# A change to a kernel

A Trainium2 kernel in raw Bass. Each change is traced through the code before it is run; then its result is given, and at the end why.

## The inputs

The reference program's inputs, by name, type and shape:

~~~text
L0_attn_hidden_states: float32 [2, 2048, 256]
L0_attn_Wq: float32 [256, 256]
L0_attn_bq: float32 [256]
L0_attn_Wqa: float32 [256, 16]
L0_attn_bqa: float32 [16]
L0_attn_Wk: float32 [256, 256]
L0_attn_bk: float32 [256]
L0_attn_Wka: float32 [256, 16]
L0_attn_bka: float32 [16]
L0_attn_Wt: float32 [256, 256]
L0_attn_bt: float32 [256]
L0_ffn_norm_weight: float32 [256]
L0_ffn_router_w: float32 [8, 256]
L0_ffn_sw1: float32 [256, 1024]
L0_ffn_sb1: float32 [1024]
L0_ffn_sw2: float32 [1024, 256]
L0_ffn_sb2: float32 [256]
L0_ffn_ew1: float32 [8, 256, 1024]
L0_ffn_eb1: float32 [8, 1024]
L0_ffn_ew2: float32 [8, 1024, 256]
L0_ffn_eb2: float32 [8, 256]
~~~

## The kernel

This version passes the check below. Parts that the changes do not touch are left out, as marked.

~~~python
from contextlib import ExitStack
import numpy as np
import concourse.bass as bass
from concourse import mybir
ALU = mybir.AluOpType
# ... lines 6 to 11 stand in the diff
P = 128
D, KD = 256, 2
H, MH = 1024, 8
E = 8
NH = 16
B, S = 2, 2048
T = B * S
NT = T // P
# ... lines 20 to 28 stand in the diff
ROW_B, ROW_C, ROW_END = 4 * NA * P, (4 * NA + 2 * NBT) * P, UNITS * P
SH = NT // 4
SA = 5
SZ = SH - SA
FIND = 2
CW = 72
NP = 2 * NT
PAIRS = 8
MAXU = T // P
W2 = KD * H
EPS_LN, EPS_RMS, EPS_W = 1e-5, 1e-8, 1e-6
SCALE = float(D // NH) ** -0.5
C_ID, C_TRI, C_ONE = 0, P, 2 * P
# ... lines 42 to 48 left out
C_LANE = C_CUM + 3 * E
C_TILE = C_LANE + P
# ... lines 51 to 66 stand in the diff
            return ctx.enter_context(nc.sbuf_tensor(name, shape, dt))
        def ps(name, shape):
            return ctx.enter_context(nc.psum_tensor(name, shape, F32))
        def sem(name):
            return ctx.enter_context(nc.semaphore(name))
        zs = nc.dram_tensor("token_in", [T, D], F32).ap()
        ys = nc.dram_tensor("token_out", [2 * T, D], F32).ap()
        x_sb = sb("x_sb", [P, NT, D])
# ... lines 75 to 77 left out
        cst = sb("cst", [P, C_ALL])
# ... lines 79 to 100 left out
        eid = sb("eid", [P, SLOTS], I32)
        pos = sb("pos", [P, 2, NT], U32)
# ... lines 103 to 108 stand in the diff
        b1 = sb("b1", [P, 2, MH])
# ... lines 110 to 116 stand in the diff
        flat = fold[:].rearrange("p a b k d -> p (a b k d)")
        prob = flat[:, 0:B * 512].rearrange("p (b n) -> p b n", b=B)
        route = flat.rearrange("p (r n) -> p r n", r=8)
        pr, pr2, ra, oh1, oh2, oh = (route[:, i, :].rearrange("p (t e) -> p t e", e=E) for i in range(6))
# ... lines 121 to 128 left out
        with ExitStack() as early:
            z_sb = early.enter_context(nc.sbuf_tensor("z_sb", [P, NT, D], F32))
            att = early.enter_context(nc.sbuf_tensor("att", [P, A_ALL], F32))
# ... lines 132 to 134 left out
            ssum, sdif, sm2, mean, var, vare, rstd, nmr = (
                early.enter_context(nc.sbuf_tensor(name, [P, NT], F32))
                for name in ("ssum", "sdif", "sm2", "mean", "var", "vare", "rstd", "nmr"))
            gk = early.enter_context(nc.sbuf_tensor("gk", [P, KD, B, 32], F32))
            pool_sb = early.enter_context(nc.sbuf_tensor("pool_sb", [P, B, KD, NH], F32))
        xhl = sb("xhl", [P, KD, 2, 512], F32R)
        hid = sb("hid", [P, 4, 512])
        hhi = sb("hhi", [P, MH * 512], F32R)
# ... lines 143 to 152 stand in the diff
        ident = cst[:, C_ID:C_ID + P]
        tri = cst[:, C_TRI:C_TRI + P]
        ones = cst[:, C_ONE:C_ONE + P]
        iota = cst[:, C_IOTA:C_IOTA + NT * E].rearrange("p (t e) -> p t e", e=E)
# ... lines 157 to 176 left out
        x_rows = x.rearrange("b (t p) d -> p (b t) d", p=P)
# ... lines 178 to 180 left out
        lanes = cst[:, C_LANE:C_LANE + P].rearrange("p (o j) -> p o j", o=1)
        tiles = cst[:, C_TILE:C_TILE + NP].rearrange("p (n o) -> p n o", o=1)
        C_POOL, C_HEAD = 0, D
# ... lines 184 to 191 stand in the diff
        w_hi = [sem("w1_hi"), sem("w2_hi")]
        w_lo = [sem("w1_lo"), sem("w2_lo")]
        xhi_ready, xlo_ready = sem("xhi_ready"), sem("xlo_ready")
        hhi_ready, hlo_ready, rank_read = sem("hhi_ready"), sem("hlo_ready"), sem("rank_read")
        xin_loaded = [sem("xin_loaded0"), sem("xin_loaded1")]
        z_stored = [sem(f"z_stored{i}") for i in range(4)]
        unit_hot_ready, lane_hot_ready, value_hot_ready = sem("unit_hot_ready"), sem("lane_hot_ready"), sem("value_hot_ready")
        found_ps = sem("found_ps")
        y_stored = [sem(f"y_stored{r}") for r in range(4)]
        idx_ready = sem("idx_ready")
# ... lines 202 to 208 stand in the diff
        def by_batch(name):
            return [sem(f"{name}{b}") for b in range(B)]
# ... lines 211 to 217 left out
        proj_ps, x1_ready = sem("proj_ps"), sem("x1_ready")
        var2_ready, zscale_ready = sem("var2_ready"), sem("zscale_ready")
        z_even, z_odd, zT_ps, zT_ready = sem("z_even"), sem("z_odd"), sem("zT_ps"), sem("zT_ready")
        nmr2_ready = sem("nmr2_ready")
        logits_sb, lgT_ps = sem("logits_sb"), sem("lgT_ps")
        logits_ps, el_ready, onehot_ready = sem("logits_ps"), sem("el_ready"), sem("onehot_ready")
        rank_ps, routed = sem("rank_ps"), sem("routed")
        up_ps, hid_ready, down_done, out_done = sem("up_ps"), sem("hid_ready"), sem("down_done"), sem("out_done")
        blkT_ps = sem("blkT_ps")
        combined_half = sem("combined_half")
        token_rows = [sem(f"token_rows{r}") for r in range(RING)]
        combined, out_stored = sem("combined"), sem("out_stored")
        kinds = "S" * SA + PATTERN + "S" * SZ
        NG = len(kinds)
        nrow = [ROWS[k] for k in kinds]
# ... lines 233 to 236 left out
        Q0 = [sum(nrow[:g]) for g in range(NG + 1)]
        use = [min(max(g - SA + 1, 0), SLOTS + 1) for g in range(NG)]
        nth = [kinds[:g].count(kinds[g]) for g in range(NG)]
        late_w1 = [g > 0 and kinds[g - 1] + kinds[g] == "CA" for g in range(NG)]
# ... lines 241 to 263 stand in the diff
            def matrix(u, h, e):
                if u >= 1:
                    sp.wait_ge(w_lo[h], u)
                src = wpack[e] if isinstance(e, int) else wpack[bass.ds(e, 1)].rearrange("a p n -> (a p) n")
                sp.dma_start(raw[:, h, :], src[:, h * W2:(h + 1) * W2]).then_inc(raw_loaded[h], 16)
            def biases(u, e):
# ... lines 270 to 273 left out
                sp.dma_start(b1[:, u % 2, :], one).then_inc(b_loaded[u % 2], 16)
                sp.dma_start(b2[:, u % 2, :], two.to_broadcast([P, D])).then_inc(b_loaded[u % 2], 16)
# ... lines 276 to 278 left out
            sp.dma_start(b2s[:, :], b2pack[E:E + 1, :].to_broadcast([P, D])).then_inc(bias_loaded, 16)
            for c in range(NC):
                sp.wait_ge(z_even, 2 * (c + 1))
                sp.wait_ge(z_odd, 2 * (c + 1))
                sp.dma_start(zs_rows[:, c * CH:(c + 1) * CH, :],
                             z_sb[:, c * CH:(c + 1) * CH, :]).then_inc(z_stored[c // 2], 16)
            def store_rows(n):
                t = 2 * n
                sp.wait_ge(combined, 2 * n + 2)
                if t >= 4 * SA:
                    sp.wait_ge(out_done, Q0[SA + SLOTS] + t - 4 * SA + 2)
                sp.dma_start(out_rows[:, t:t + 2, :], x_sb[:, t:t + 2, :]).then_inc(out_stored, 16)
            def expert_id(j):
                return sp.value_load(eid[0:1, slot_of[j]:slot_of[j] + 1], min_val=0, max_val=E - 1)
            sp.wait_ge(routed, 1)
# ... lines 294 to 299 left out
            for j in range(SLOTS):
# ... lines 301 to 305 left out
                sp.wait_ge(out_done, Q0[g])
                biases(u + 1, e)
                e = after
            for r in range(4):
                sp.wait_ge(y_stored[r], 16 * len(range(r, QX, 4)))
            sp.wait_ge(w_lo[1], SLOTS + 2)
            for n in range(NT // 2):
                if n >= RING:
                    sp.wait_ge(combined, 2 * (n - RING) + 2)
                for k in range(2):
                    sp.dma_start(ring[n % RING][:, k, :, :], ys_rows[k][:, 2 * n:2 * n + 2, :]).then_inc(token_rows[n % RING], 16)
# ... lines 317 to 320 left out
            sp.wait_ge(out_stored, 16 * NT // 2)
        @block.gpsimd
        def _(pool):
            nc.gpsimd.memset(half[:], -0.5).then_inc(pool_step, 1)
            pool.wait_ge(pool_step, 1)
            for i, (a, z) in enumerate(GRP):
                pool.wait_ge(var_ready, i + 1)
                nc.gpsimd.tensor_tensor(rstd[:, a:z], vare[:, a:z], half[:, 0:z - a], ALU.pow).then_inc(rstd_ready, 1)
            for i, (a, z) in enumerate(ZGRP):
                pool.wait_ge(var2_ready, i + 1)
                nc.gpsimd.tensor_tensor(zscale[:, a:z], vare[:, a:z], half[:, 0:z - a], ALU.pow).then_inc(zscale_ready, 1)
# ... lines 332 to 338 left out
            def scatter(j, q):
                n = Q0[SA + j] - Q0[SA] + q
                y = unit_of[j] + q
                pool.wait_ge(out_done, Q0[SA + j] + q + 1)
# ... lines 343 to 352 left out
            for j in range(SLOTS):
# ... lines 354 to 356 left out
                for q in range(nrow[SA + j]):
                    scatter(j, q)
        @block.tensor
# ... lines 360 to 367 stand in the diff
                    for k in range(KD):
                        last = nc.tensor.transpose(psT[:, q % 2, k * 256 + tt * P:k * 256 + (tt + 1) * P],
# ... lines 370 to 376 stand in the diff
                           start=(n == 0), stop=(n == KD - 1))
# ... lines 378 to 419 left out
            def pool_rows(b, r):
# ... lines 421 to 425 left out
                mm(psD[:, b, C_SUM:C_SUM + P], sel, small[:, b, 5:6].to_broadcast([P, P]), start=True, stop=True).then_inc(pooled_ps[b], 1)
            def turn_pooled(b, r):
# ... lines 428 to 430 left out
                                               pooled[:, b, k * P:(k + 1) * P], ident)
# ... lines 432 to 437 stand in the diff
                        last = mm(psD[:, b, C_HEAD + n * P:C_HEAD + (n + 1) * P], wmat[:, k, n * P:(n + 1) * P],
# ... lines 439 to 450 left out
            def project(q):
                before = [p for p in range(q) if proj_bank[p] == proj_bank[q]]
                if before:
                    pe.wait_ge(x1_ready, before[-1] + 1)
                b = 2 * q // (NT // B)
                if q % (NT // 4) == 0:
                    pe.wait_ge(m_ready[b], 1)
                pair = psU[:, proj_bank[q], :].rearrange("p (t n) -> p t n", t=2)
                for tt in range(2):
                    t = 2 * q + tt
                    for k in range(KD):
                        mm(pair[:, tt, :], xT[:, t // 4, k, t % 4 * P:(t % 4 + 1) * P], mt[:, b, k, :],
                           start=(tt == 0 and k == 0), stop=False)
                if q % (NT // 4) == 0:
                    pe.wait_ge(crow_ready[b], 1)
                last = mm(pair, one2[:, :], cpair[:, b:b + 1, :].to_broadcast([2, 2, D]), start=False, stop=True)
                last.then_inc(proj_ps, 1)
            def turn_z(q):
                pe.wait_ge(z_even, q + 1)
                pe.wait_ge(z_odd, q + 1)
                if q >= 2:
                    pe.wait_ge(zT_ready, q - 1)
                for tt in range(2):
                    for k in range(KD):
                        last = nc.tensor.transpose(psT[:, q % 2, k * 256 + tt * P:k * 256 + (tt + 1) * P],
                                                   z_sb[:, 2 * q + tt, k * P:(k + 1) * P], ident)
                last.then_inc(zT_ps, 1)
            def router(b):
                pe.wait_ge(zT_ready, (b + 1) * NT // 4)
                pe.wait_ge(rw_ready, 1)
                for k in range(KD):
                    for g in range(4):
                        n = 4 * b + g
                        last = mm(psD[32 * g:32 * g + 32, b, :], rwT[:, k, :], xT[:, n, k, :],
                                  start=(k == 0), stop=(k == KD - 1))
# ... lines 486 to 494 stand in the diff
                    pe.wait_ge(idx_ready, 1)
                for q in range(nrow[SA + j]):
# ... lines 497 to 499 left out
            def find(i):
                pe.wait_ge(lane_hot_ready, i + 1)
                pe.wait_ge(value_hot_ready, i + 1)
                for n in range(PAIRS):
                    last = mm(psT[:, 0, 0:2 * CW], lane_hot[:, i % 2, n, :],
                              value_hot[i % 2][:, n].rearrange("p s c -> p (s c)"),
                              start=(i == 0 and n == 0), stop=(i == NP // PAIRS - 1 and n == PAIRS - 1))
                last.then_inc(found_ps, 1)
# ... lines 508 to 522 left out
            def turn_hidden(g):
                for j in range(2):
                    n = G0[g] + 2 + j
                    pe.wait_ge(hid_ready, n - 1)
                    for i in range(4):
                        last = nc.tensor.transpose(psU[:, n % 4, i * P:(i + 1) * P], hid[:, (n - 2) % 4, i * P:(i + 1) * P], ident)
                    last.then_inc(up_ps, 1)
            def up(g, slot, groups=None):
                pe.wait_ge(xhi_ready, g + 1)
                rows, per = nrow[g] * P, 4 // nrow[g]
                for j in groups or range(2 * nrow[g]):
                    n = G0[g] + j
                    if n >= 4:
                        pe.wait_ge(hid_ready, n - 3)
                    for i in range(per):
                        acc = psU[:, n % 4, i * rows:(i + 1) * rows]
                        cols = [slice(k * H + (j * per + i) * P, k * H + (j * per + i + 1) * P) for k in range(KD)]
                        for k in range(KD):
                            mm(acc, whi[slot][:, cols[k]], xhl[:, k, 0, 0:rows], start=(k == 0), stop=False)
                        for k in range(KD):
                            mm(acc, wlo[slot][:, cols[k]], xhl[:, k, 0, 0:rows], start=False, stop=False)
                        if j == 0 and i == 0:
                            pe.wait_ge(xlo_ready, g + 1)
                        for k in range(KD):
                            last = mm(acc, whi[slot][:, cols[k]], xhl[:, k, 1, 0:rows], start=False, stop=(k == KD - 1))
                    last.then_inc(up_ps, 1)
            def down(g, slot):
                rows = nrow[g] * P
                for q in range(nrow[g]):
# ... lines 552 to 555 left out
                    late = kinds[g] == "S" and g > SA and q == 0
                    if q == nrow[g] - 1 and kinds[g + 1:g + 2] == "C":
# ... lines 558 to 564 stand in the diff
                        part = slice(c * rows + q * P, c * rows + (q + 1) * P)
                        mm(acc, hhi[:, part], wpair[slot][:, :, c * D:(c + 1) * D], start=(c == 0), stop=False)
                    def rest(c):
                        if q == 0 and c * rows % 512 == 0:
                            pe.wait_ge(hlo_ready, L0[g] + c * rows // 512 + 1)
                        part = slice(c * rows + q * P, c * rows + (q + 1) * P)
                        return mm(acc[:, 1, :], hlo[:, part], whi[slot][:, c * D:(c + 1) * D], start=False, stop=(c == MH - 1))
                    first = MH - 1 if late else 4 if kinds[g] == "C" else MH
# ... lines 573 to 578 stand in the diff
                        high(c)
                    for c in range(early, MH):
                        last = rest(c)
                    last.then_inc(down_done, 1)
# ... lines 583 to 591 stand in the diff
            fold_query()
# ... lines 593 to 650 left out
            turn_z(5)
            project(11)
            turn_z(6)
# ... lines 654 to 675 stand in the diff
            pe.wait_ge(zT_ready, NT // 2)
            for r in range(2):
                pe.wait_ge(logits_sb, r + 1)
                for i in range(4):
                    last = nc.tensor.transpose(psT[:, r, i * P:(i + 1) * P], lgT[:, r, i * P:(i + 1) * P], ident)
# ... lines 681 to 696 stand in the diff
        def _(act):
            copy = ACT.Copy
            def rows_out(q):
                act.wait_ge(xnT_ps, q + 1)
                nc.scalar.activation(xT[:, q // 2, :, q % 2 * 256:(q % 2 + 1) * 256],
                                     psT[:, q % 2, :].rearrange("p (k n) -> p k n", k=KD),
# ... lines 703 to 709 stand in the diff
                act.wait_ge(nmr2_ready, i + 1)
                for t in range(ZGRP[i][0] + 1, ZGRP[i][1], 2):
                    nc.scalar.activation(z_sb[:, t, :], x_sb[:, t, :], ACT.Identity, bias=nmr[:, t:t + 1],
                                         scale=zscale[:, t:t + 1]).then_inc(z_odd, 1)
            def split_hi(h, u, slot):
                act.wait_ge(raw_loaded[h], 16 * (u + 1))
                for half in (slice(0, W2 // 2), slice(W2 // 2, W2)):
                    nc.scalar.activation(whi[slot][:, half], raw[:, h, half], copy).then_inc(w_hi[h], 1)
# ... lines 718 to 721 left out
            def probs_out(b, r):
                act.wait_ge(probT_ps[b], r + 1)
                nc.scalar.activation(eT[:, b].rearrange("p i g h -> p (i g h)"), psU[:, 2 + b, :],
                                     copy).then_inc(probT_ready[b], 1)
# ... lines 726 to 729 left out
            def mix_out(b):
                act.wait_ge(m_ps[b], 1)
                nc.scalar.activation(mt[:, b].rearrange("p k n -> p (k n)"), psU[:, b, :], copy).then_inc(m_ready[b], 1)
            def z_out(q):
                act.wait_ge(zT_ps, q + 1)
                for k in range(KD):
                    last = nc.scalar.activation(xT[:, q // 2, k, q % 2 * 256:(q % 2 + 1) * 256], psT[:, q % 2, k * 256:(k + 1) * 256],
                                                copy, scale=nw[:, k:k + 1])
                last.then_inc(zT_ready, 1)
            def logits_out(r):
                act.wait_ge(logits_ps, r + 1)
                nc.scalar.activation(lgT[:, r, :], psD[:, r, :], copy).then_inc(logits_sb, 1)
            def turned_hi(g):
                rows = nrow[g] * P
# ... lines 744 to 758 left out
            def z_outs(first, end):
                for q in range(first, end):
                    z_out(q)
# ... lines 762 to 790 left out
            z_out(2)
            mix_out(1)
# ... lines 793 to 803 stand in the diff
                act.wait_ge(up_ps, n + 1)
                if n >= 4:
                    act.wait_ge(hlo_ready, lows_before[n - 4] + 1)
                if kinds[g] == "C" and j < 2:
                    nc.scalar.activation(hid[:, n % 4, :], psU[:, n % 4, :], copy).then_inc(hid_ready, 1)
                    return
                for i in range(per):
                    m = (j - 2 if kinds[g] == "C" else j) * per + i
# ... lines 812 to 818 stand in the diff
            def hidden(g):
# ... lines 820 to 840 stand in the diff
                nc.scalar.activation(
                    pr[:, r * 16:(r + 1) * 16, :].rearrange("p (g i) e -> p i g e", g=4),
                    psT[:, r, :].rearrange("p (i g e) -> p i g e", i=4, g=4)[:, :, :, 0:E],
# ... lines 844 to 847 left out
            for g in range(NG):
# ... lines 849 to 861 left out
                if g == FIND + 1:
                    row_values(6)
                    row_values(7)
                    act.wait_ge(found_ps, NP // PAIRS)
                if g == 0:
                    act.wait_ge(rank_ps, 1)
                    nc.scalar.activation(posm[:], psT[:, 1, 0:NT * E].rearrange("p (t e) -> p e t", e=E), copy)
                    nc.scalar.activation(tot[:], psT[:, 1, NT * E:2 * NT * E].rearrange("p (t e) -> p e t", e=E),
                                         copy).then_inc(rank_read, 1)
                if g + 1 < NG and use[g + 1] > use[g]:
# ... lines 872 to 875 left out
                    else:
                        act.wait_ge(down_done, Q0[g])
# ... lines 878 to 882 left out
        def _(dve):
# ... lines 884 to 889 left out
            def moments(a, z, rms, ready):
                st = stats[:, a:z, :]
                V.tensor_tensor(ssum[:, a:z], st[:, :, 1], st[:, :, 4], ALU.add)
# ... lines 893 to 910 stand in the diff
                a, z = GRP[i]
                link(stats_of(z // CH - 1))
                moments(a, z, False, var_ready)
            def offsets(i):
                a, z = GRP[i]
                dve.wait_ge(rstd_ready, i + 1)
# ... lines 917 to 923 stand in the diff
                dve.wait_ge(fold_ps, 1)
# ... lines 925 to 935 left out
            def row_max(b, r):
                dve.wait_ge(score_ps[b], r + 1)
                V.tensor_reduce(small[:, b, 1:2], psU[:, b, :], X, ALU.max).then_inc(rowmax_ready[b], 1)
# ... lines 939 to 976 left out
            def folded_key(b):
                dve.wait_ge(key_ps[b], 1)
                V.tensor_copy(bk_[:, b], psD[:, b, C_FOLD:C_FOLD + KD * P].rearrange("p (k h) -> p k h", k=KD)[:, :, 0:32])
# ... lines 980 to 985 stand in the diff
                for n in range(KD):
# ... lines 987 to 995 left out
            def add_rows(q):
                dve.wait_ge(proj_ps, q + 1)
                pair = x_sb[:, 2 * q:2 * q + 2, :]
                V.tensor_tensor(pair, psU[:, 2 * (q % 2) if q < NT // 4 else q % 4, :]
                                .rearrange("p (t n) -> p t n", t=2), pair, ALU.add).then_inc(x1_ready, 1)
                dve.wait_ge(x1_ready, q + 1)
                for t in (2 * q, 2 * q + 1):
                    last = V.bn_stats(stats[:, t, :], x_sb[:, t, :])
                return last
            def second_moments(i):
                a, z = ZGRP[i]
                link(add_rows(z // 2 - 1))
                moments(a, z, True, var2_ready)
            def z_rows_even(i):
                dve.wait_ge(zscale_ready, i + 1)
# ... lines 1011 to 1019 stand in the diff
                for k in range(KD):
                    if kinds[g] == "S":
                        last = V.tensor_tensor(xhl[:, k, 1, :], xT[:, nth[g], k, :], xhl[:, k, 0, :].bitcast(F32), ALU.subtract)
                    else:
# ... lines 1024 to 1029 stand in the diff
            offsets(0)
            normalise_even(0, 8)
# ... lines 1032 to 1051 left out
            dve.wait_ge(table_loaded, 16)
# ... lines 1053 to 1091 left out
            add_rows(9)
            first_lo(1, 1)
            add_rows(10)
# ... lines 1095 to 1113 stand in the diff
                for j in range(first, end):
                    low(g, j)
            def hidden(g):
                if late_w1[g]:
                    low(g, 0)
                    whole_half(use[g] + 1, 0)
                    lows(g, 1, 3)
                    whole_half(use[g] + 1, 1)
                    lows(g, 3, 8)
                else:
                    lows(g, 0, 2 * nrow[g])
# ... lines 1125 to 1130 left out
            def out_rows_of(g, q):
                n, u = Q0[g] + q, use[g]
                acc = psD[:, n % 2, :].rearrange("p (s n) -> p s n", s=2)
                if kinds[g] == "S":
                    row = x_sb[:, 4 * nth[g] + q, :]
                    if g > SA:
                        dve.wait_ge(bias_added, NT)
                    dve.wait_ge(down_done, n + 1)
                    V.tensor_tensor(row, acc[:, 0, :], row, ALU.add).then_inc(half_added, 1)
                else:
                    y = n - Q0[SA]
                    row = yo[:, y % 4, :]
                    dve.wait_ge(b_loaded[u % 2], 32 * (u // 2 + 1))
                    dve.wait_ge(down_done, n + 1)
                    if y >= 4:
                        dve.wait_ge(y_stored[y % 4], 16 * (y // 4))
                    V.tensor_tensor(row, acc[:, 0, :], b2[:, u % 2, :], ALU.add).then_inc(half_added, 1)
                dve.wait_ge(half_added, n + 1)
                V.tensor_tensor(row, acc[:, 1, :], row, ALU.add).then_inc(out_done, 1)
# ... lines 1150 to 1156 left out
            def finish(g):
# ... lines 1158 to 1162 left out
                if nrow[g] == 4:
# ... lines 1164 to 1171 left out
                        half_lo(1, u, 1)
                    out_rows_of(g, 2)
# ... lines 1174 to 1181 stand in the diff
                    half_lo(1, u, 1)
                    for q in range(nrow[g]):
                        out_rows_of(g, q)
# ... lines 1185 to 1187 left out
            def shared_bias(i):
                if i == 0:
                    dve.wait_ge(bias_loaded, 16)
                    dve.wait_ge(out_done, 4 * SA)
                for t in range(3 * i, min(NT, 3 * i + 3)):
                    V.tensor_tensor(x_sb[:, t, :], x_sb[:, t, :], b2s[:], ALU.add).then_inc(bias_added, 1)
            def over_e(ap):
                return ap.rearrange("p (t o) -> p t o", o=1).to_broadcast([P, NT, E])
            def line(tensor):
                return tensor[:].rearrange("p t e -> p (t e)")
# ... lines 1198 to 1208 left out
            link(V.reciprocal(line(pr), line(pr)))
            best(pr, 0, oh1)
            lows(0, 4, 8)
# ... lines 1212 to 1218 stand in the diff
            link(V.reciprocal(top[:, 5, :], top[:, 4, :]))
            V.tensor_tensor(top[:, 6, :], top[:, 0, :], top[:, 5, :], ALU.mult)
# ... lines 1221 to 1300 left out
            def hot(i):
                pair = slice(i * PAIRS, (i + 1) * PAIRS)
# ... lines 1303 to 1314 stand in the diff
                row, tile = psT[:, 0, 0:CW], psT[:, 0, CW:2 * CW]
                V.tensor_copy(found[:, 0, :], row)
                link(V.tensor_scalar(found[:, 1, :], row, 0.0, float(2 * T + 1), ALU.is_equal, ALU.mult))
# ... lines 1318 to 1320 left out
                V.tensor_scalar(src[:], dst[:], T - 1, None, ALU.bitwise_and).then_inc(idx_ready, 1)
# ... lines 1322 to 1339 left out
            hidden(2)
            for q in range(4):
                hot(2 + q)
# ... lines 1343 to 1350 stand in the diff
            turned_lo(4)
            out_rows_of(3, 2)
            out_rows_of(3, 3)
# ... lines 1354 to 1359 stand in the diff
                dve.wait_ge(token_rows[r], 32 * (n // RING + 1))
                dve.wait_ge(out_done, Q0[SA + SLOTS] + max(0, 2 * n + 2 - 4 * SA) if summed else 4 * SA)
# ... lines 1362 to 1369 left out
            for g in range(SA + SLOTS, NG):
# ... lines 1371 to 1373 left out
                for q in range(4):
                    if 2 * done > 4 * nth[g] + q:
                        dve.wait_ge(combined, 4 * nth[g] + q + 1)
# ... lines 1377 to 1400 left out
def rows_first(m):
    return np.ascontiguousarray(m.reshape(KD, P, -1).transpose(1, 0, 2).reshape(P, -1))
def kernel(**inputs):
    import concourse.bacc as bacc
    from concourse.bass_utils import run_bass_kernel_spmd
    a = {k: np.asarray(v) for k, v in inputs.items()}
    A, F = "L0_attn_", "L0_ffn_"
# ... lines 1408 to 1418 stand in the diff
    w2 = w2.reshape(E + 1, MH, P, D).transpose(0, 2, 1, 3).reshape(E + 1, P, W2)
    arrays = {
        "x": a[A + "hidden_states"],
# ... lines 1422 to 1438 left out
~~~

## The check

Each version is built for the chip and then run in the instruction-level simulator with its race detector on. The run must end, and the outputs must be finite and agree with the reference within bounds. A version can fail by a data race, a semaphore race, a deadlock, NaN or inf, wrong values, a read of memory that it has not written, or a refusal by the build. The simulator fills memory that was never written with NaN and refuses most reads of bytes that still belong to an earlier tile.

## Change 1, to the kernel above

~~~diff
--- before.py
+++ after.py
@@ -6,6 +6,7 @@
 ACT = mybir.ActivationFunctionType
 F32 = mybir.dt.float32
 F32R = mybir.dt.float32r
+BF16 = mybir.dt.bfloat16
 I32 = mybir.dt.int32
 U32 = mybir.dt.uint32
 X = mybir.AxisListType.X
@@ -20,9 +21,9 @@
 CH = 4
 NC = NT // CH
 GRP = [(0, 8), (8, 16), (16, 24), (24, 32)]
-ZGRP = [(0, 8), (8, 16), (16, 24), (24, 28), (28, 32)]
+ZGRP = [(0, 8), (8, 16), (16, 24), (24, 32)]
 ROWS = {"S": 4, "A": 4, "B": 2, "C": 1}
-PATTERN = "ABACABACABCABACABACABCABABC"
+PATTERN = "BACABBACABACABBACABACACABAC"
 NA, NBT, NCT = (PATTERN.count(k) for k in "ABC")
 SLOTS = NA + NBT + NCT
 UNITS = 4 * NA + 2 * NBT + NCT
@@ -51,16 +52,17 @@
 C_ROW = C_TILE + NP
 C_HILO = C_ROW + 1
 C_ALL = C_HILO + 1
-A_WQ, A_WK, A_WT = 0, KD * D, 2 * KD * D
-A_WQT, A_WKT = 3 * KD * D, 4 * KD * D
-A_WQA = 5 * KD * D
+A_WQT = 0
+A_WQA = KD * D
 A_WKA = A_WQA + KD * 32
 A_BQ = A_WKA + KD * 32
 A_BK = A_BQ + KD
 A_RW = A_BK + KD
 A_BQA = A_RW + KD * 32
 A_BKA = A_BQA + 1
-A_ALL = A_BKA + 1
+A_WQ = A_BKA + 1
+A_WK, A_WT, A_WKT = A_WQ + KD * D, A_WQ + 2 * KD * D, A_WQ + 3 * KD * D
+A_ALL = A_WKT + KD * D
 def build(nc, x, consts, attn, norm, bt, wpack, b1pack, b2pack, out):
     with ExitStack() as ctx:
         def sb(name, shape, dt=F32):
@@ -103,6 +105,12 @@
         dst = sb("dst", [P, CW], U32)
         src = sb("src", [P, CW], U32)
         raw = sb("raw", [P, 2, W2])
+        with ExitStack() as routing:
+            routing.enter_context(nc.sbuf_tensor("two_slots", [P, 2, 2, W2], F32))
+            unit_hot = [routing.enter_context(nc.sbuf_tensor(f"unit_hot{i}", [P, PAIRS, CW], BF16)) for i in range(2)]
+            value_hot = [routing.enter_context(nc.sbuf_tensor(f"value_hot{i}", [P, PAIRS, 2, CW], BF16)) for i in range(2)]
+            ones_hot = routing.enter_context(nc.sbuf_tensor("ones_hot", [P, NT * E], BF16))
+            tri_hot = routing.enter_context(nc.sbuf_tensor("tri_hot", [P, 2, P], BF16))
         w = sb("w", [P, 3, 2, W2], F32R)
         wpair = [w[:, 0], w[:, 1], w[:, 2], w3]
         whi, wlo = ([pair[:, i, :] for pair in wpair] for i in range(2))
@@ -110,7 +118,7 @@
         b2 = sb("b2", [P, 2, D])
         b2s = sb("b2s", [P, D])
         with ExitStack() as routing:
-            lane_hot = routing.enter_context(nc.sbuf_tensor("lane_hot", [P, 2, PAIRS, P], F32R))
+            lane_hot = routing.enter_context(nc.sbuf_tensor("lane_hot", [P, 2, PAIRS, P], BF16))
         xin = sb("xin", [P, 2, 4, D])
         fold = sb("fold", [P, 2, B, KD, D])
         gt, mt = fold[:, 0], fold[:, 1]
@@ -143,10 +151,6 @@
         hlo = sb("hlo", [P, MH * 512], F32R)
         RING = 4
         ring = [xT[:, r].rearrange("p k n -> p (k n)").rearrange("p (k t d) -> p k t d", k=2, t=2) for r in range(RING)]
-        spot = w[:, 2].rearrange("p s n -> p (s n)")
-        HOT = PAIRS * CW
-        value_hot = [spot[:, 2 * i * HOT:2 * (i + 1) * HOT].rearrange("p (n s c) -> p n s c", s=2, c=CW) for i in range(2)]
-        unit_hot = [spot[:, (4 + i) * HOT:(5 + i) * HOT].rearrange("p (n c) -> p n c", c=CW) for i in range(2)]
         psT = ps("psT", [P, 2, 512])
         psU = ps("psU", [P, 4, 512])
         psD = ps("psD", [P, 2, 512])
@@ -184,8 +188,9 @@
         C_FOLD, C_SB, C_SUM, C_MAX = 0, 2 * P, 2 * P, 3 * P
         def wide(ap, n):
             return ap.rearrange("p (o n) -> p o n", o=1).to_broadcast([ap.shape[0], P // n, n])
+        first_loaded = [sem(f"first_loaded{t}") for t in range(2 * CH)]
         x_loaded = [sem(f"x_loaded{c}") for c in range(NC)]
-        cst_loaded, table_loaded, att_loaded = sem("cst_loaded"), sem("table_loaded"), sem("att_loaded")
+        cst_loaded, table_loaded, att_loaded, fold_loaded = sem("cst_loaded"), sem("table_loaded"), sem("att_loaded"), sem("fold_loaded")
         nw_loaded, bt_loaded, rw_ready = sem("nw_loaded"), sem("bt_loaded"), sem("rw_ready")
         raw_loaded = [sem("raw_loaded0"), sem("raw_loaded1")]
         b_loaded = [sem("b_loaded0"), sem("b_loaded1")]
@@ -202,7 +207,7 @@
         bias_loaded = sem("bias_loaded")
         half_added, bias_added = sem("half_added"), sem("bias_added")
         dve_step, pool_step = sem("dve_step"), sem("pool_step")
-        var_ready, rstd_ready = sem("var_ready"), sem("rstd_ready")
+        var_ready, rstd_ready, fill_ready = sem("var_ready"), sem("rstd_ready"), sem("fill_ready")
         nmr_ready, xn_even, xn_odd = sem("nmr_ready"), sem("xn_even"), sem("xn_odd")
         xnT_ps, xnT_ready = sem("xnT_ps"), sem("xnT_ready")
         fold_ps, aq_ready = sem("fold_ps"), sem("aq_ready")
@@ -241,23 +246,26 @@
         slot_of = [nth[g] + {"A": 0, "B": NA, "C": NA + NBT}[kinds[g]] for g in range(SA, SA + SLOTS)]
         unit_of = [{"A": 4 * nth[g], "B": 4 * NA + 2 * nth[g], "C": 4 * NA + 2 * NBT + nth[g]}[kinds[g]]
                    for g in range(SA, SA + SLOTS)]
-        casts = [sum(2 * nrow[f] for f in range(g) if kinds[f] in "BC") for g in range(NG)]
+        casts = [4 + sum(2 * nrow[f] for f in range(g) if kinds[f] in "BC") for g in range(NG)]
         QX = Q0[SA + SLOTS] - Q0[SA]
         rows_of_side = [sum(nrow[SA + i] for i in range(j + 1) if i % 2 == j % 2) for j in range(SLOTS)]
+        by_dve = [t for a, z in GRP for t in range(a, z) if t % 2 == 0 or (z <= 16 and t == z - 1)]
+        by_act = [t for t in range(NT) if t not in by_dve]
         block = ctx.enter_context(nc.Block())
         @block.sync
         def _(sp):
             def load_x(c):
                 sp.dma_start(x_sb[:, c * CH:(c + 1) * CH, :],
                              x_rows[:, c * CH:(c + 1) * CH, :]).then_inc(x_loaded[c], 16)
-            load_x(0)
-            load_x(1)
+            for t in range(2 * CH):
+                sp.dma_start(x_sb[:, t:t + 1, :], x_rows[:, t:t + 1, :]).then_inc(first_loaded[t], 16)
+            load_x(2)
             sp.dma_start(cst[:, 0:C_EYE], consts[:, 0:C_EYE]).then_inc(cst_loaded, 16)
-            load_x(2)
             load_x(3)
-            sp.dma_start(att[:, :], attn).then_inc(att_loaded, 16)
+            sp.dma_start(att[:, 0:A_WQ], attn[:, 0:A_WQ]).then_inc(fold_loaded, 16)
             for c in range(4, NC):
                 load_x(c)
+            sp.dma_start(att[:, A_WQ:A_ALL], attn[:, A_WQ:A_ALL]).then_inc(att_loaded, 16)
             sp.dma_start(nw[:, :], norm).then_inc(nw_loaded, 16)
             sp.dma_start(cst[:, C_EYE:C_ALL], consts[:, C_EYE:C_ALL]).then_inc(table_loaded, 16)
             sp.dma_start(bt_bc[:, :], bt.to_broadcast([P, D])).then_inc(bt_loaded, 16)
@@ -360,8 +368,11 @@
         def _(pe):
             mm = nc.tensor.matmul
             def turn_rows(q):
-                pe.wait_ge(xn_even, q + 1)
-                pe.wait_ge(xn_odd, q + 1)
+                for t in (2 * q, 2 * q + 1):
+                    if t in by_dve:
+                        pe.wait_ge(xn_even, by_dve.index(t) + 1)
+                    else:
+                        pe.wait_ge(xn_odd, by_act.index(t) + 1)
                 if q >= 2:
                     pe.wait_ge(xnT_ready, q - 1)
                 for tt in range(2):
@@ -370,7 +381,7 @@
                                                    z_sb[:, 2 * q + tt, k * P:(k + 1) * P], ident)
                 last.then_inc(xnT_ps, 1)
             def fold_query():
-                pe.wait_ge(att_loaded, 16)
+                pe.wait_ge(fold_loaded, 16)
                 for k in range(KD):
                     for n in range(KD):
                         mm(psD[:, 0, C_FOLD + k * P:C_FOLD + (k + 1) * P], wqT[:, n, k * P:(k + 1) * P], wide(wqa[:, n, :], 32),
@@ -432,6 +443,7 @@
                 last.then_inc(pooledT_ps[b], 1)
             def project_pooled(b, r):
                 pe.wait_ge(pooled_sb[b], r + 1)
+                pe.wait_ge(att_loaded, 16)
                 wmat = (wq, wk)[r]
                 for n in range(KD):
                     for k in range(KD):
@@ -486,9 +498,8 @@
                 last.then_inc(logits_ps, 1)
             def ranks():
                 pe.wait_ge(onehot_ready, 1)
-                ohf = oh[:].rearrange("p t e -> p (t e)")
-                mm(psT[:, 1, 0:NT * E], tri, ohf, start=True, stop=True)
-                mm(psT[:, 1, NT * E:2 * NT * E], ones, ohf, start=True, stop=True).then_inc(rank_ps, 1)
+                mm(psT[:, 1, 0:NT * E], tri_hot[:, 0, :], ones_hot[:], start=True, stop=True)
+                mm(psT[:, 1, NT * E:2 * NT * E], tri_hot[:, 1, :], ones_hot[:], start=True, stop=True).then_inc(rank_ps, 1)
             def turn(j):
                 pe.wait_ge(xin_loaded[j % 2], 16 * rows_of_side[j])
                 if j == 0:
@@ -558,7 +569,9 @@
                         up_rows(g + 1)
                     def high(c):
                         if q == 0 and c * rows % 512 == 0:
-                            if nrow[g] == 4:
+                            if g == 0 and c < 4:
+                                pe.wait_ge(hhi_ready, c + 1)
+                            elif nrow[g] == 4:
                                 pe.wait_ge(hid_ready, G0[g] + c + 1)
                             else:
                                 pe.wait_ge(hhi_ready, casts[g] + c * rows // 512 + 1)
@@ -573,6 +586,8 @@
                     early = MH - 2 if late else 4 if kinds[g] == "C" else 0
                     for c in range(first):
                         high(c)
+                    if q == nrow[g] - 1 and kinds[g + 1:g + 2] == "C":
+                        turn_hidden(g + 1)
                     for c in range(early):
                         rest(c)
                     for c in range(first, MH):
@@ -583,9 +598,12 @@
                     if g == 0 and q == 2:
                         ranks()
                     if g == FIND:
-                        find(2 + q)
-                    if g == FIND + 1 and q >= 2:
-                        find(4 + q)
+                        find(1 + q)
+                    if g == FIND + 1 and q < 2:
+                        find(6 + q)
+            pe.wait_ge(fill_ready, 1)
+            for _ in range(18):
+                mm(psU[:, 3, 0:256], flat[:, 0:P], flat[:, 0:256], start=True, stop=True)
             pe.wait_ge(cst_loaded, 16)
             for q in range(4):
                 turn_rows(q)
@@ -654,22 +672,23 @@
             project(12)
             turn_z(7)
             project(13)
+            project(14)
+            project(15)
             router(0)
             turn_z(8)
             turn_z(9)
-            turn_z(10)
-            turn_z(11)
-            project(14)
-            project(15)
             pe.wait_ge(w_lo[0], 1)
             pe.wait_ge(x1_ready, NT // 2 - 3)
             up(0, 0, (0,))
-            turn_z(12)
+            turn_z(10)
             pe.wait_ge(x1_ready, NT // 2 - 2)
             up(0, 0, (1,))
+            turn_z(11)
+            pe.wait_ge(x1_ready, NT // 2)
+            up(0, 0, (2,))
+            turn_z(12)
             turn_z(13)
-            pe.wait_ge(x1_ready, NT // 2)
-            up(0, 0, (2, 3))
+            up(0, 0, (3,))
             turn_z(14)
             turn_z(15)
             router(1)
@@ -681,16 +700,15 @@
                 last.then_inc(lgT_ps, 1)
             for g in range(NG):
                 u = use[g]
-                if kinds[g] == "C":
-                    turn_hidden(g)
-                else:
+                if kinds[g] != "C":
                     pe.wait_ge(w_lo[0], u + 1)
                     up(g, 2 * u % 4, range(4, 8) if g == 0 else None)
                 if 0 <= g + 1 - SA < SLOTS:
                     turn(g + 1 - SA)
                 if g == FIND:
                     find(0)
-                    find(1)
+                if g == FIND + 1:
+                    find(5)
                 pe.wait_ge(w_lo[1], u + 1)
                 down(g, (2 * u + 1) % 4)
         @block.scalar
@@ -703,7 +721,7 @@
                                      copy).then_inc(xnT_ready, 1)
             def normalise_odd(i):
                 act.wait_ge(nmr_ready, i + 1)
-                for t in range(GRP[i][0] + 1, GRP[i][1], 2):
+                for t in [t for t in by_act if GRP[i][0] <= t < GRP[i][1]]:
                     nc.scalar.activation(z_sb[:, t, :], x_sb[:, t, :], ACT.Identity, bias=nmr[:, t:t + 1],
                                          scale=rstd[:, t:t + 1]).then_inc(xn_odd, 1)
             def z_rows_odd(i):
@@ -793,11 +811,9 @@
             z_out(3)
             z_rows_odd(1)
             z_outs(4, 8)
-            logits_out(0)
             z_rows_odd(2)
             turned_hi(0)
-            z_outs(8, 12)
-            z_rows_odd(3)
+            z_outs(8, 10)
             def evict(g, j):
                 u, rows, per = use[g], nrow[g] * P, 4 // nrow[g]
                 n = G0[g] + j
@@ -812,7 +828,7 @@
                     acc = psU[:, n % 4, i * rows:(i + 1) * rows]
                     last = nc.scalar.activation(hid[:, n % 4, i * rows:(i + 1) * rows], acc, ACT.Relu,
                                                 bias=b1[:, u % 2, m:m + 1])
-                    if rows == 512:
+                    if rows == 512 and (g or j >= 4):
                         last = nc.scalar.activation(hhi[:, j * 512:(j + 1) * 512], acc, ACT.Relu,
                                                     bias=b1[:, u % 2, m:m + 1])
                 last.then_inc(hid_ready, 1)
@@ -820,21 +836,22 @@
                 act.wait_ge(b_loaded[use[g] % 2], 32 * (use[g] // 2 + 1))
                 for j in range(steps[g]):
                     evict(g, j)
-            z_out(12)
             act.wait_ge(b_loaded[0], 32)
             act.wait_ge(z_stored[1], 32)
             act.wait_ge(z_stored[2], 32)
             evict(0, 0)
-            z_out(13)
+            z_out(10)
             evict(0, 1)
-            z_rows_odd(4)
+            z_out(11)
+            logits_out(0)
+            evict(0, 2)
+            z_outs(12, 14)
+            evict(0, 3)
             z_outs(14, 16)
-            evict(0, 2)
             logits_out(1)
-            evict(0, 3)
             def row_values(i):
                 act.wait_ge(unit_hot_ready, i + 1)
-                nc.scalar.activation(value_hot[i % 2][:, :, 0, :], unit_hot[i % 2].bitcast(F32), copy,
+                nc.scalar.activation(value_hot[i % 2][:, :, 0, :], unit_hot[i % 2][:], copy,
                                      scale=cst[:, C_ROW:C_ROW + 1]).then_inc(value_hot_ready, 1)
             for r in range(2):
                 act.wait_ge(lgT_ps, r + 1)
@@ -893,18 +910,21 @@
                 V.tensor_tensor(sm2[:, a:z], st[:, :, 2], st[:, :, 5], ALU.add)
                 link(V.tensor_tensor(sdif[:, a:z], st[:, :, 1], st[:, :, 4], ALU.subtract))
                 V.tensor_scalar(mean[:, a:z], ssum[:, a:z], 0.5, None, ALU.mult)
-                V.tensor_scalar(sm2[:, a:z], sm2[:, a:z], 1.0 / D, None, ALU.mult)
+                V.tensor_scalar(sm2[:, a:z], sm2[:, a:z], 1.0 / D, 0.0 if rms else EPS_LN, ALU.mult, ALU.add)
                 link(V.scalar_tensor_tensor(sdif[:, a:z], sdif[:, a:z], 0.25, sdif[:, a:z], ALU.mult, ALU.mult))
+                if not rms:
+                    V.tensor_tensor(vare[:, a:z], sdif[:, a:z], sm2[:, a:z], ALU.add).then_inc(ready, 1)
+                    return
                 link(V.tensor_tensor(var[:, a:z], sdif[:, a:z], sm2[:, a:z], ALU.add))
-                if not rms:
-                    V.tensor_scalar(vare[:, a:z], var[:, a:z], EPS_LN, None, ALU.add).then_inc(ready, 1)
-                    return
                 link(V.tensor_scalar(vare[:, a:z], var[:, a:z], EPS_LN, None, ALU.add))
                 V.scalar_tensor_tensor(vare[:, a:z], vare[:, a:z], EPS_RMS, var[:, a:z],
                                        ALU.mult, ALU.add).then_inc(ready, 1)
             def stats_of(c):
-                dve.wait_ge(x_loaded[c], 16)
+                if c >= 2:
+                    dve.wait_ge(x_loaded[c], 16)
                 for t in range(c * CH, (c + 1) * CH):
+                    if c < 2:
+                        dve.wait_ge(first_loaded[t], 16)
                     last = V.bn_stats(stats[:, t, :], x_sb[:, t, :])
                 return last
             def first_moments(i):
@@ -917,7 +937,7 @@
                 V.scalar_tensor_tensor(nmr[:, a:z], mean[:, a:z], -1.0, rstd[:, a:z],
                                        ALU.mult, ALU.mult).then_inc(nmr_ready, 1)
             def normalise_even(a, z):
-                for t in range(a, z, 2):
+                for t in [t for t in by_dve if a <= t < z]:
                     V.tensor_scalar(z_sb[:, t, :], x_sb[:, t, :], mean[:, t:t + 1], rstd[:, t:t + 1],
                                     ALU.subtract, ALU.mult).then_inc(xn_even, 1)
             def folded_query():
@@ -980,6 +1000,7 @@
                 V.tensor_tensor(small[:, b, 0:1], psD[:, b, C_SB:C_SB + 1], att[:, A_BKA:A_BKA + 1],
                                 ALU.add).then_inc(key_ready[b], 1)
             def pooled_key(b):
+                dve.wait_ge(att_loaded, 16)
                 own_head(b, 1)
                 link(V.tensor_tensor(dred[:, b, :], dred[:, b, :], att[:, A_BK:A_BK + KD], ALU.add))
                 link(V.tensor_tensor(pk[:, b, :], dred[:, b, :], pq[:, b, :], ALU.mult))
@@ -1011,9 +1032,9 @@
                 a, z = ZGRP[i]
                 V.scalar_tensor_tensor(nmr[:, a:z], mean[:, a:z], -1.0, zscale[:, a:z],
                                        ALU.mult, ALU.mult).then_inc(nmr2_ready, 1)
-                for t in range(a, z, 2):
+                for t in range(a, z, 1 if i == len(ZGRP) - 1 else 2):
                     V.tensor_scalar(z_sb[:, t, :], x_sb[:, t, :], mean[:, t:t + 1], zscale[:, t:t + 1],
-                                    ALU.subtract, ALU.mult).then_inc(z_even, 1)
+                                    ALU.subtract, ALU.mult).then_inc(z_odd if t % 2 else z_even, 1)
             def turned_lo(g):
                 dve.wait_ge(xhi_ready, g + 1)
                 rows = nrow[g] * P
@@ -1024,6 +1045,7 @@
                         last = V.scalar_tensor_tensor(xhl[:, k, 1, 0:rows], psT[:, k, 0:rows], nw[:, k:k + 1],
                                                       xhl[:, k, 0, 0:rows].bitcast(F32), ALU.mult, ALU.subtract)
                 last.then_inc(xlo_ready, 1)
+            V.memset(flat[:, 0:256], 1.0).then_inc(fill_ready, 1)
             stats_of(0)
             first_moments(0)
             stats_of(2)
@@ -1095,19 +1117,20 @@
             second_moments(2)
             add_rows(12)
             z_rows_even(2)
+            add_rows(13)
+            add_rows(14)
             second_moments(3)
             turned_lo(0)
-            add_rows(14)
             z_rows_even(3)
-            second_moments(4)
-            z_rows_even(4)
             def low(g, j):
                 n = G0[g] + (j + 2 if kinds[g] == "C" else j)
                 part = slice(j * 512, (j + 1) * 512)
                 dve.wait_ge(hid_ready, n + 1)
-                if nrow[g] < 4:
+                if nrow[g] < 4 or (g == 0 and j < 4):
                     V.tensor_copy(hhi[:, part], hid[:, n % 4, :]).then_inc(hhi_ready, 1)
-                    dve.wait_ge(hhi_ready, casts[g] + j + 1)
+                    dve.wait_ge(hhi_ready, (casts[g] if g else 0) + j + 1)
+                    if kinds[g] == "C":
+                        dve.wait_ge(down_done, Q0[g])
                 V.tensor_tensor(hlo[:, part], hid[:, n % 4, :], hhi[:, part].bitcast(F32),
                                 ALU.subtract).then_inc(hlo_ready, 1)
             def lows(g, first, end):
@@ -1174,8 +1197,9 @@
                     if ahead:
                         half_lo(0, u + 1, 0)
                         half_lo(0, u + 1, 1)
-                    out_rows_of(g, 3)
-                    if kinds[g] == "A":
+                    if kinds[g + 1] != "C":
+                        out_rows_of(g, 3)
+                    if kinds[g] == "A" and kinds[g + 1] != "C":
                         shared_bias(nth[g])
                 else:
                     half_lo(1, u, 0)
@@ -1212,7 +1236,8 @@
             out_rows_of(0, 0)
             link(V.scalar_tensor_tensor(line(pr2), line(oh1), -2.0, line(pr), ALU.mult, ALU.add))
             best(pr2, 2, oh2)
-            V.tensor_tensor(line(oh), line(oh1), line(oh2), ALU.add).then_inc(onehot_ready, 1)
+            V.tensor_copy(tri_hot[:].rearrange("p s n -> p (s n)"), cst[:, C_TRI:C_TRI + 2 * P])
+            V.tensor_tensor(ones_hot[:], line(oh1), line(oh2), ALU.add).then_inc(onehot_ready, 1)
             out_rows_of(0, 1)
             link(V.tensor_tensor(top[:, 4, :], top[:, 0, :], top[:, 2, :], ALU.add))
             link(V.tensor_scalar(top[:, 4, :], top[:, 4, :], EPS_W, None, ALU.add))
@@ -1303,12 +1328,12 @@
                 unit, lane = (place[:, s, pair].rearrange("p (n o) -> p n o", o=1) for s in range(2))
                 if i >= 2:
                     dve.wait_ge(found_ps, i - 1)
-                V.tensor_tensor(unit_hot[i % 2], lanes[:, :, 0:CW].to_broadcast([P, PAIRS, CW]),
+                V.tensor_tensor(unit_hot[i % 2][:], lanes[:, :, 0:CW].to_broadcast([P, PAIRS, CW]),
                                 unit.to_broadcast([P, PAIRS, CW]), ALU.is_equal).then_inc(unit_hot_ready, 1)
                 V.tensor_tensor(lane_hot[:, i % 2], lanes.to_broadcast([P, PAIRS, P]),
                                 lane.to_broadcast([P, PAIRS, P]), ALU.is_equal)
                 dve.wait_ge(unit_hot_ready, i + 1)
-                V.tensor_tensor(value_hot[i % 2][:, :, 1, :], unit_hot[i % 2].bitcast(F32),
+                V.tensor_tensor(value_hot[i % 2][:, :, 1, :], unit_hot[i % 2][:],
                                 tiles[:, pair].to_broadcast([P, PAIRS, CW]), ALU.mult).then_inc(lane_hot_ready, 1)
             def rows_of_slots():
                 dve.wait_ge(found_ps, NP // PAIRS)
@@ -1343,8 +1368,9 @@
                 out_rows_of(2, q)
                 if q == 0:
                     turned_lo(3)
-            hidden(3)
+            lows(3, 0, 4)
             hot(6)
+            lows(3, 4, 8)
             out_rows_of(3, 0)
             hot(7)
             out_rows_of(3, 1)
@@ -1354,6 +1380,9 @@
             rows_of_slots()
             for g in range(4, SA + SLOTS):
                 hidden(g)
+                if kinds[g] == "C":
+                    out_rows_of(g - 1, 3)
+                    shared_bias(nth[g - 1])
                 finish(g)
             def combine(n, summed):
                 r = n % RING
@@ -1408,11 +1437,10 @@
     heads = lambda m: np.concatenate([m, np.zeros((D, 32 - NH), np.float32)], 1)
     head_bias = lambda v: np.concatenate([v, np.zeros(32 - NH, np.float32)] * 4)[:, None]
     attn = np.concatenate([
-        rows_first(a[A + "Wq"]), rows_first(a[A + "Wk"]), rows_first(a[A + "Wt"]),
-        rows_first(a[A + "Wq"].T), rows_first(a[A + "Wk"].T),
-        rows_first(heads(a[A + "Wqa"])), rows_first(heads(a[A + "Wka"])),
+        rows_first(a[A + "Wq"].T), rows_first(heads(a[A + "Wqa"])), rows_first(heads(a[A + "Wka"])),
         rows_first(a[A + "bq"]), rows_first(a[A + "bk"]),
-        rows_first(np.concatenate([a[F + "router_w"].T, np.zeros((D, 32 - E), np.float32)], 1)), head_bias(a[A + "bqa"]), head_bias(a[A + "bka"])], 1)
+        rows_first(np.concatenate([a[F + "router_w"].T, np.zeros((D, 32 - E), np.float32)], 1)), head_bias(a[A + "bqa"]), head_bias(a[A + "bka"]),
+        rows_first(a[A + "Wq"]), rows_first(a[A + "Wk"]), rows_first(a[A + "Wt"]), rows_first(a[A + "Wk"].T)], 1)
     w1 = np.concatenate([a[F + "ew1"], a[F + "sw1"][None]])
     w2 = np.concatenate([a[F + "ew2"], a[F + "sw2"][None]])
     w1 = w1.reshape(E + 1, KD, P, H).transpose(0, 2, 1, 3).reshape(E + 1, P, W2)
~~~

### Trace

1. Diff, in order.
- BF16 is added. ZGRP drops from five groups to four. PATTERN is permuted.
- The attention block is re-laid, with WQT first.
- `unit_hot`, `value_hot`, `ones_hot`, `tri_hot` become bf16 and sit under `w`, past `two_slots`. `lane_hot` is bf16.
- New semaphores: `first_loaded`, `fold_loaded`, `fill_ready`. `casts` starts at 4. `by_dve`/`by_act` are added.
- SP loads eight single tiles and splits att into two DMAs.
- PE: new `turn_rows` waits, `fold_loaded`, an att wait in `project_pooled`, bf16 `ranks`, an `hhi_ready` branch in `high`, `turn_hidden` inside `down`, a new find order, 18 fill matmuls, and projects moved ahead of `router(0)`.
- ACT: odd rows of the last z group and four hhi casts are removed; z_out, evict and logits are reordered.
- DVE: EPS folded in, all rows of the last z group, hhi casts for g=0, a C wait on `down_done`, delayed `out_rows_of(g,3)` and `shared_bias`, and reordered hot calls.

2. PATTERN, counted by letter: old has A 12, B 8, C 7; new reads B A C A B B A C A B A C A B B A C A B A C A C A B A C, again 12/8/7. UNITS and SLOTS therefore hold. Every C follows an A. BB and S→B are new neighbours. Could a second B overwrite hhi while the first is read? `finish(g)` for a B runs every `out_rows_of`, each waiting `down_done`, before the next `hidden`. For g=4, `kinds[5]` is B, so `out_rows_of(4, 3)` also runs first. No overlap.

3. Placement. `two_slots` takes 32768 B; the hot buffers take 2304+4608+512+512 = 7936 B. The sum of 40704 is below w's 49152, so they all lie in w slot 2. Unit 0 uses slots 0 and 1; slot 2 belongs to unit 1, first used at g=5. ACT waits `found_ps` 8 at g=3, and the ranks matmuls precede find on PE. `lane_hot` shrinks from 8 KiB to 4 KiB under the 8 KiB `xin`. No growth.

4. Is bf16 exact enough? Hot entries and triangle entries are 0 or 1. Row values have a zero test for "empty", consistent with 1..128. Tile values would be 0 to 63, six significant bits. The table's construction is left out. Sums accumulate in fp32 PSUM, and both operands of each matmul are bf16. `tri_hot` copies cst columns C_TRI to C_TRI+2P, which are tri then ones. The copy precedes the `onehot_ready` instruction on DVE, whose queue is strict FIFO in the Trainium skill's VectorE/TensorE queue description. `oh` is no longer written; its only printed reader was `ranks`.

5. Loads. `x_loaded[0]` and `[1]` lose their increments; `stats_of` waits on them only for c>=2. The att offsets give 512+64+64+2+2+64+1+1 = 710 columns, then WQ, WK, WT, WKT; the host concatenation matches. The second DMA may finish in any order relative to the first; `fold_query` waits `fold_loaded`, and `project_pooled` waits `att_loaded` before wq or wk. The lines reading wkT and Wt are left out.

6. Row counts. `by_dve` is 0,2,4,6,7,8,...,14,15,16,18,...; `by_act` is 1,3,5,9,11,13,17,... For q=3, tiles 6 and 7 need `xn_even` 4 and 5. For q=4, tile 8 needs even 6 and tile 9 needs odd 4. For q=15, tile 31 is the last `by_act` entry. All satisfiable.

7. Fill. DVE memsets `flat[:, 0:256]`, and PE waits `fill_ready` before reading it. Later writers of fold come after PE results such as `fold_ps`, and PE matmuls complete in order. psU bank 3 has no reader until a real group starts it.

8. Is `z_odd` a semaphore race? ACT gives 12 increments (groups 0..2), DVE gives 4. If DVE's could precede ACT's 12th, a wait for 12 would be ambiguous. DVE runs `turned_lo(0)`, which begins `dve.wait_ge(xhi_ready, g + 1)`, before `z_rows_even(3)`. ACT runs `z_rows_odd(2)` before `turned_hi(0)`. With ACT's FIFO, DVE's first `z_odd` increment follows ACT's last. That pair of lines orders them. `z_even` remains DVE alone; each total is 16, as SP's c=7 needs.

9. Early deadlock check. project(14) needs x1 11, project(15) needs x1 12; DVE reaches 12 in `second_moments(2)`, which needs only proj 12. `up(0,0,(0,))` needs `xlo_ready`, after add_rows(15), whose project(15) is already issued. Bank reuse: up 0..3 need x1 13, 14, 15, 16; the waits are 13, 14, 16, 16. turn_z(10) needs zT 9 and turn_z(11) needs zT 10, both from `z_outs(8, 10)`. turn_z(12) needs z_out(10), after evict(0,0). turn_z(14) needs z_out(12), after evict(0,2), whose up(2) precedes. No cycle.

10. DVE now writes hhi parts 0..3 for g=0. Taking the early stack's order, hhi begins 16 KiB into z_sb, so part j covers tiles 16+2j and 17+2j. Could z rows still be read there? ACT waits `z_stored[1]` and `[2]` before evict(0,0), and DVE waits `hid_ready`. PE's turn_z(8),(9) precede up 0; turn_z(10),(11) precede up 2, hence parts 2 and 3. Those reads are over. `hhi_ready` then runs 1..4, `high` waits c+1, and later groups start from casts 4.

11. A→C. In down(A, q=3), `first` is 8, so all hhi reads are issued before `turn_hidden`. C's DVE copies depend on its transposes, so hhi is free. `rest` still reads hlo; `dve.wait_ge(down_done, Q0[g])` stands before hlo is written. turn_hidden needs C's first evictions, from up issued earlier in the same q. down(A,3) needs `out_done` only from row 1, while `out_rows_of(A, 3)` follows hidden(C) on DVE. down(C) uses the other psD bank, last read by row 2. Order of `out_done` and `half_added` stays n-ascending. ACT's loop order around evict is left out; the printed `down_done` wait is for Q0[g] under the next unit's split.

12. Find. find(0) then 1..4 in g=2, 5 before down(3), then 6 and 7 after q=0 and q=1. hot(5) needs find(3), after down(2,2). hot(6) needs find(4), after down(2,3). hot(7) needs find(5), before down(3). find(6) needs hot(6), already before lows(3,4,8); find(7) needs hot(7), after out_rows(3,0). start and stop stay on 0 and 7 in psT bank 0, with no printed transposes there meanwhile. The chain advances.

13. Moments: EPS_LN is added to sm2, then sdif; same vare. rms adds 0.0 and still writes `var`. `shared_bias` moves to the C iteration with `nth[g-1]`, the A's index.

14. Weighing: no fault is established. The riskiest new accesses are DVE's `z_odd` increments, ordered by `turned_lo(0)`'s `xhi_ready` wait, and C's early hlo write, held by the `down_done` wait. Remaining doubt lies in left-out readers of att and ACT's loop order. The forecast is a pass.

Verdict before the run: it passes the check (chance of passing: 77 in 100).

### Result

The version passed the check. It also gave the right result on a Trainium2 chip.

## Why change 1 passed

A near version failed with a data race:

~~~text
RaceCondition: Single-core race (core 0)
WRITE(hlo) without proper synchronization with prior op READ(hlo) which is PE instruction #1303, but this WRITE is only synchronized with PE instructions through #1298.
Prior Instruction I-3346 :  PE Matmult out=[dt.float32@psD_set+768:[[1024, 128], [1, 256]]] in=[dt.float32r@w_set+4096:[[12288, 128], [1, 256]], dt.float32r@hlo_set+384:[[4096, 128], [1, 128]]] start_tensor_calc=False stop_tensor_calc=False tile_size=(128, 128) tile_position=(0, 0) 
[cut]
~~~

From that version to this one:

~~~diff
--- before.py
+++ after.py
@@ -1130,4 +1130,6 @@
                     V.tensor_copy(hhi[:, part], hid[:, n % 4, :]).then_inc(hhi_ready, 1)
                     dve.wait_ge(hhi_ready, (casts[g] if g else 0) + j + 1)
+                    if kinds[g] == "C":
+                        dve.wait_ge(down_done, Q0[g])
                 V.tensor_tensor(hlo[:, part], hid[:, n % 4, :], hhi[:, part].bitcast(F32),
                                 ALU.subtract).then_inc(hlo_ready, 1)
~~~

The weakest place is the new early `turn_hidden(g + 1)` inside `down`. For an A before a C it is issued after the eight `high` calls of q=3 but before the eight `rest(c)` matmuls that read `hlo`. So C's `hid_ready` shows only that PE reached the transposes. That frees `hhi` for the copy, but not `hlo`. The added `dve.wait_ge(down_done, Q0[g])` closes the gap: its increment sits on the last `rest` of A's row 3, and TensorE matmuls complete in program order, as the Trainium skill's TensorE page states.

The near version lacks exactly those two lines. Its message has PE reading `hlo_set+384`, which is c=0, q=3 of a 512-column group, into `psD_set+768`, the second half of bank 1. Slot 1 (`w_set+4096`) and bank 1 fit the A at g=6 (u=2, n=25). The write ordered only through PE #1298, against the read at #1303, is likely the subtract of the C at g=7; the message does not name the writer.

In the kernel before the change, `turn_hidden(g)` ran at the top of C's iteration, after A's whole `down`, so `hid_ready` already covered the reads. The rule comes from the code's semaphores and the message.

The trace in hindsight. Step 11 decided it: `rest` "still reads hlo", and the `down_done` wait stands before the write; step 14 ranked that access among the riskiest. Step 4's row and tile values and step 11's claim that down(A,3) needs `out_done` "only from row 1" rested on left-out lines, as did step 8's assumption that `turned_hi` raises `xhi_ready`. The pass settles step 14's doubts about att readers and ACT's loop order for the simulator; the chip gave a right result too.

To carry over. When a PE producer is moved ahead of matmuls that still read a buffer, check whether the semaphore chain from that producer was also what released the buffer for overwriting, and look for a wait on the last reader before the write.
